# A change to a kernel

A Trainium2 kernel in raw Bass. Each change is traced through the code before it is run; then its result is given, and at the end why.

## The inputs

The reference program's inputs, by name, type and shape:

~~~text
L0_attn_x: float32 [2, 1024, 256]
L0_attn_wq: float32 [256, 256]
L0_attn_wk: float32 [256, 256]
L0_attn_wv: float32 [256, 256]
L0_attn_wo: float32 [256, 256]
L0_attn_fq1_w: float32 [16, 16]
L0_attn_fq1_b: float32 [16]
L0_attn_fq2_w: float32 [16, 16]
L0_attn_fq2_b: float32 [16]
L0_attn_fk1_w: float32 [16, 16]
L0_attn_fk1_b: float32 [16]
L0_attn_fk2_w: float32 [16, 16]
L0_attn_fk2_b: float32 [16]
L0_attn_norm_w: float32 [16]
L0_ffn_ln1_w: float32 [256]
L0_ffn_wq: float32 [256, 2048]
L0_ffn_wk: float32 [256, 512]
L0_ffn_wv: float32 [256, 512]
L0_ffn_wo: float32 [2048, 256]
L0_ffn_ln2_w: float32 [256]
L0_ffn_gate_w: float32 [256, 8]
L0_ffn_w1: float32 [8, 256, 1024]
L0_ffn_w2: float32 [8, 1024, 256]
L0_ffn_w3: float32 [8, 256, 1024]
~~~

## The kernel

This version passes the check below. Parts that the changes do not touch are left out, as marked.

~~~python
from contextlib import ExitStack
import concourse.bass as bass
from concourse import mybir
F32 = mybir.dt.float32
F32R = mybir.dt.float32r
BF16 = mybir.dt.bfloat16
U32 = mybir.dt.uint32
ALU = mybir.AluOpType
ACT = mybir.ActivationFunctionType
AX = mybir.AxisListType
P = 128
D = 256
KB = D // P
BATCH, SEQ = 2, 1024
NT = BATCH * SEQ // P
TB = SEQ // P
DK = 16
HB = P // DK
NH, NKV, DH = 32, 8, 64
G = NH // NKV
E, F = 8, 1024
FB = F // P
TOPK = 2
NS = TOPK * NT + E - 1
UR = 3
assert NS % UR == 0
RUN = NS // UR
HALF = SEQ // 2
PAIRS = TB * (TB + 1) // 2
EPS = 1e-5
# ... lines 31 to 64 stand in the diff
        def sb(name, shape, dt=F32):
            return ctx.enter_context(nc.sbuf_tensor(name, shape, dt))
        def wait_alone(engine, sem, value):
            value = engine.to_reg(value)
            engine.wait_ge(S("constants_ready"), NCONST)
# ... lines 70 to 75 stand in the diff
            return x[:].rearrange("p (b t) -> p b t", b=BATCH)[:, :, 1:TB] if part else x[:].rearrange("p (b t) -> p b t", b=BATCH)[:, :, 0:1]
        sems = {}
        def S(name):
            if name not in sems:
                sems[name] = ctx.enter_context(nc.semaphore(name))
            return sems[name]
        bank = [ctx.enter_context(nc.psum_tensor(f"bank{i}", [P, 512], F32)) for i in range(4)]
        wide = ctx.enter_context(nc.psum_tensor("wide", [P, 4, 512], F32))
        x_all = sb("x_all", [P, NT, D])
        acc = sb("acc", [P, NT, D])
        rT_all = sb("rT_all", [P, KB, NT * P])
        wo2 = sb("wo2", [P, NKV, 2, D])
        ident = sb("ident", [P, P])
        identb = sb("identb", [P, P], BF16)
        tri = sb("tri", [P, P])
        above = sb("above", [P, P], BF16)
# ... lines 92 to 94 left out
        arena = sb("arena", [P, UR * 3 * KB * F])
        def part(at, n, pattern, **dims):
            return arena[:, at:at + n].rearrange(pattern, **dims)
# ... lines 98 to 116 left out
        at = 10 * KB * D
        n = KB * BATCH * HB * P
        qx = part(at, n, "p (k b h c) -> p k b h c", k=KB, b=BATCH, h=HB)
        sm = part(at + n, n, "p (k b h c) -> p k b h c", k=KB, b=BATCH, h=HB)
        vp = part(at + 2 * n, BATCH * 2 * D, "p (b j c e) -> p b j c e", b=BATCH, c=4, e=DK)
        vpad = part(at + 2 * n, BATCH * 2 * D, "p (b k j r e) -> p b k j r e", b=BATCH, k=KB, r=2, e=2 * DK)
        spare = wo2[:].rearrange("p g j d -> p (g j d)")
# ... lines 124 to 162 stand in the diff
        hrstd = sb("hrstd", [P, NT])
        hmean = sb("hmean", [P, NT, 2])
        stf = sb("stf", [P, NT, 6])
        hT = part(0, KB * NT * P, "p (k n) -> p k n", k=KB)
        squares = part(KB * NT * P, NT * D, "p (t d) -> p t d", t=NT)
# ... lines 168 to 178 left out
        place = sb("place", [P, E, NT])
# ... lines 180 to 208 left out
        block = ctx.enter_context(nc.Block())
        @block.sync
        def _(sp):
            for n, w in enumerate(("fq1", "fq2", "fk1", "fk2")):
                sp.dma_start(small[:, n * DK:(n + 1) * DK], a[f"L0_attn_{w}_w"].rearrange("e d -> d e"), allow_slow_non_contiguous=True).then_inc(S("small_loaded"), 16)
            for n, w in enumerate(("fq1_b", "fq2_b", "fk1_b", "fk2_b", "norm_w")):
                sp.dma_start(small[:, 4 * DK + n:4 * DK + n + 1], a[f"L0_attn_{w}"].rearrange("(e o) -> e o", o=1)).then_inc(S("small_loaded"), 16)
            for n, w in enumerate(("wq", "wk", "wv", "wo")):
                sp.dma_start(wnat[:, n], a[f"L0_attn_{w}"].rearrange("(k p) d -> p k d", p=P)).then_inc(S("wnat_loaded"), 16)
            for t, w in ((ln1, "ln1_w"), (ln2, "ln2_w")):
                for k in range(KB):
                    sp.dma_start(t[:, k:k + 1], a[f"L0_ffn_{w}"][k * P:(k + 1) * P].rearrange("(e o) -> e o", o=1)).then_inc(S("ln_loaded"), 16)
            sp.dma_start(gate[:], a["L0_ffn_gate_w"].rearrange("(k p) e -> p k e", p=P)).then_inc(S("ln_loaded"), 16)
            wo_v = a["L0_ffn_wo"].rearrange("(g u j d) n -> u d g j n", g=NKV, u=2, j=2)
            wq_v = a["L0_ffn_wq"].rearrange("(k p) n -> p k n", p=P)
# ... lines 224 to 242 stand in the diff
            xs_v = xs.rearrange("(s p) d -> p s d", p=P)
            sp.wait_ge(S("slots_known"), 1)
            with sp.Fori(0, NS // UR) as it:
                for u in range(UR):
                    sp.wait_ge(S(f"slot_done{u}"), it)
                    slot = it + u * RUN
                    e = sp.value_load(slotei[0:1, bass.ds(slot, 1)], min_val=0, max_val=E - 1)
                    fresh = sp.value_load(freshi[0:1, bass.ds(slot, 1)], min_val=0, max_val=1)
                    sp.dma_start(w1_e[u], w1_v[:, bass.ds(e, 1)].rearrange("p o k f -> p (o k) f"), cond=fresh != 0).then_inc(S(f"w1_loaded{u}"), 16)
                    sp.dma_start(w3_e[u], w3_v[:, bass.ds(e, 1)].rearrange("p o k f -> p (o k) f"), cond=fresh != 0).then_inc(S(f"w3_loaded{u}"), 16)
                    sp.dma_start(w2_e[u], w2_v[:, bass.ds(e, 1)].rearrange("p o f d -> p (o f) d"), cond=fresh != 0).then_inc(S(f"w2_loaded{u}"), 16)
                    sp.wait_ge(S("xs_scattered"), 16 * TOPK * NT)
                    sp.dma_start(xs_sb[u], xs_v[:, bass.ds(slot, 1)].rearrange("p o d -> p (o d)")).then_inc(S(f"xs_loaded{u}"), 16)
            sp.wait_ge(S("slot_done0"), NS // UR)
            sp.dma_start(xs_sb[0], xs_v[:, NS - 1]).then_inc(S("xs_loaded0"), 16)
            out_v = out.rearrange("b (t p) d -> p (b t) d", p=P)
            for i in range(NT):
                sp.wait_ge(S("out_ready"), i + 1)
                sp.dma_start(out_v[:, i:i + 1], x_all[:, i:i + 1]).then_inc(S("stored"), 16)
            sp.wait_ge(S("stored"), 16 * NT)
        @block.gpsimd
        def _(gp):
            nc.gpsimd.memset(ident[:], 0.0).then_inc(S("constants_ready"), 1)
            nc.gpsimd.memset(tri[:], 1.0).then_inc(S("constants_ready"), 1)
            nc.gpsimd.memset(above[:], 0.0).then_inc(S("constants_ready"), 1)
# ... lines 268 to 281 left out
            gp.wait_ge(S("constants_ready"), 14)
# ... lines 283 to 292 left out
            gp.wait_ge(S("constants_ready"), 20)
            nc.gpsimd.affine_select(out=headmask[:], in_=headmask[:], compare_op=ALU.is_ge, fill=0.0, base=DK - 1,
                                    pattern=[[DK, HB]], channel_multiplier=-1).then_inc(S("constants_ready"), 1)
            nc.gpsimd.tensor_copy(identb[:], ident[:]).then_inc(S("constants_ready"), 1)
            nc.gpsimd.tensor_copy(rep[:], ident[0:DK, 0:DK].rearrange("p (o e) -> p o e", o=1).to_broadcast([DK, HB, DK])).then_inc(S("constants_ready"), 1)
            nc.gpsimd.memset(vp[:], 0.0).then_inc(S("constants_ready"), 1)
            nc.gpsimd.memset(state[:], 0.0).then_inc(S("constants_ready"), 1)
            gp.wait_ge(S("constants_ready"), NCONST - 1)
            nc.gpsimd.tensor_scalar(bd[:], headmask[:].rearrange("p (h o) -> p h o", o=1).to_broadcast([P, HB, DK]), 1.0 / DK, None, ALU.mult).then_inc(S("constants_ready"), 1)
            def power(i, n, dst, src, asked, given):
                gp.wait_ge(S(asked), i + 1)
                nc.gpsimd.tensor_tensor(dst, src, neghalf[:].to_broadcast([P, n]), ALU.pow).then_inc(S(given), 1)
            def x_power(part):
                gp.wait_ge(S("ve_x"), part + 1)
                dst = x_part(hrstd, part)
                nc.gpsimd.tensor_tensor(dst, x_part(hve, part), neghalf[:].rearrange("p (o t) -> p o t", o=1).to_broadcast(dst.shape), ALU.pow).then_inc(S("rstd_x"), 1)
            x_power(0)
            def pair_step(s, front, back):
                if front:
                    gp.wait_ge(S("qT_ready"), s + 1)
                    if front and back:
                        gp.wait_ge(S("scores1"), 4 * s)
                    for b in range(BATCH):
                        nc.gpsimd.tensor_tensor(qx[:, 0, b], qT[:, 0, b:b + 1, :].to_broadcast([P, HB, P]),
                                                headmask[:].rearrange("p (h o) -> p h o", o=1).to_broadcast([P, HB, P]),
                                                ALU.mult).then_inc(S("qx0_ready"), 1)
                if back:
                    for name in ("ao", "x1", "y"):
                        power(s - 1, BATCH, rstd[:], ve[:], "ve_" + name, "rstd_" + name)
            pair_step(0, True, False)
            x_power(1)
            with gp.Fori(1, TB) as s:
                pair_step(s, True, True)
# ... lines 326 to 345 stand in the diff
            gp.wait_ge(S("xs_zeroed"), 16)
            for t in range(NT):
                for k in range(TOPK):
                    nc.gpsimd.indirect_dma_start(out=xs, out_offset=bass.IndirectOffsetOnAxis(ap=rowi[:, k, t:t + 1], axis=0),
                                                 in_=t_all[:, t], in_offset=None).then_inc(S("xs_scattered"), 16)
            ys_v = ys.rearrange("(s p) d -> p s d", p=P)
            with gp.Fori(0, NS // UR) as it:
                for u in range(UR):
                    gp.wait_ge(S(f"y_ready{u}"), it + 1)
                    gp.dma_start(ys_v[:, bass.ds(it + u * RUN, 1)].rearrange("p o d -> p (o d)"), y_sb[u][:]).then_inc(S(f"ys_stored{u}"), 16)
            for u in range(UR):
                gp.wait_ge(S(f"ys_stored{u}"), 16 * (NS // UR))
            for t in range(NT):
                for k in range(TOPK):
                    nc.gpsimd.indirect_dma_start(out=yg[:, t, k], out_offset=None, in_=ys,
                                                 in_offset=bass.IndirectOffsetOnAxis(ap=rowi[:, k, t:t + 1], axis=0)).then_inc(S(f"gathered{t // 4}"), 16)
        @block.scalar
        def _(act):
            act.dma_start(x_all[:], a["L0_attn_x"].rearrange("b (t p) d -> p (b t) d", p=P)).then_inc(S("x_loaded"), 16)
            act.wait_ge(S("small_psum"), 1)
            nc.scalar.copy(smallr[:], bank[3][:, 4 * DK:4 * DK + 5]).then_inc(S("smallr_ready"), 1)
            act.wait_ge(S("smallr_ready"), 1)
            nc.scalar.activation(fbias_q[:], smallr[:, 0:1], ACT.Copy, scale=DK ** -0.5).then_inc(S("fbias_q_ready"), 1)
            act.wait_ge(S("fbias_q_ready"), 1)
            act.wait_ge(S("wT_psum"), 1)
            nc.scalar.copy(wvT, bank[2][:].rearrange("p (k d) -> p k d", k=KB)).then_inc(S("wT_ready"), 1)
            act.wait_ge(S("wT_psum"), 2)
            nc.scalar.activation(woT, bank[3][:].rearrange("p (k d) -> p k d", k=KB), ACT.Copy, scale=normw).then_inc(S("wT_ready"), 1)
            for n in range(4):
                act.wait_ge(S("wfeat_psum"), n + 1)
                nc.scalar.copy(wfeat[:, n], wide[:, n, :].rearrange("p (k d) -> p k d", k=KB)).then_inc(S("wfeat_ready"), 1)
            def whole(x):
                return x.rearrange("p k b c -> p (k b c)")
            def pair_step(s, front, back):
                if front:
# ... lines 381 to 383 left out
                    nc.scalar.copy(whole(xnT[:]), bank[3][:]).then_inc(S("xnT_ready"), 1)
# ... lines 385 to 394 left out
                if back:
# ... lines 396 to 398 left out
                    nc.scalar.activation(oms[:], bank[3][:], ACT.Sqrt, bias=eps[:, 0:1]).then_inc(S("oms_ready"), 1)
                if front:
# ... lines 401 to 403 left out
                    nc.scalar.activation(whole(k1s), bank[0][:], ACT.Identity, bias=fbias[:, 2:3]).then_inc(S("k1_ready"), 1)
# ... lines 405 to 417 left out
                    nc.scalar.copy(whole(ktok), bank[1][:]).then_inc(S("ktok_ready"), 1)
                if back:
# ... lines 420 to 433 left out
                    for k in range(KB):
                        ins = nc.scalar.activation(rT_all[:, k].rearrange("p (b t c) -> p b t c", b=BATCH, t=TB)[:, :, bass.ds(s - 1, 1)].rearrange("p b o c -> p b (o c)"),
                                                   bank[1][:, k * BATCH * P:(k + 1) * BATCH * P].rearrange("p (b c) -> p b c", b=BATCH), ACT.Copy, scale=ln1[:, k:k + 1])
                    ins.then_inc(S("rT_ready"), 1)
            act.wait_ge(S("constants_ready"), NCONST)
            nc.scalar.activation(junk[:, 0, 0:1], eps[:], ACT.Sqrt).then_inc(S("sqrt_loaded"), 1)
            act.wait_ge(S("sqrt_loaded"), 1)
            act.wait_ge(S("ln_loaded"), 16 * (2 * KB + 1))
            pair_step(0, True, False)
# ... lines 443 to 487 stand in the diff
                nc.scalar.copy(hT[:, 0, t * 4 * P:(t + 1) * 4 * P], turned_bank(t, 0)).then_inc(S("hT0_ready"), 1)
            for i in range(NT):
                ins = nc.scalar.activation(squares[:, i], acc[:, i], ACT.Square, accum_out=hss[:, i:i + 1])
            ins.then_inc(S("hss_ready"), 1)
            act.wait_ge(S("glog_ready"), 1)
            nc.scalar.activation(glog[:], glog[:], ACT.Exp).then_inc(S("gexp_ready"), 1)
            for i in range(NT):
                ins = nc.scalar.activation(t_all[:, i], acc[:, i], ACT.Copy, scale=hrstd[:, i:i + 1])
# ... lines 496 to 502 left out
            with act.Fori(0, NS // UR) as it:
                for u in range(UR):
                    slot = it * UR + u
                    for half in range(2):
                        act.wait_ge(S("up_psum"), slot * 2 + half + 1)
                        act.wait_ge(S("gated_ready"), slot * 2)
                        nc.scalar.activation(relu[half], wide[:, half, :], ACT.Relu).then_inc(S("relu_ready"), 1)
# ... lines 510 to 512 left out
                    nc.scalar.copy(y_sb[u][:], bank[u][:, 0:D]).then_inc(S(f"y_ready{u}"), 1)
            for quarter in range(4):
                cols = slice(quarter * (NT // 4), (quarter + 1) * (NT // 4))
                act.wait_ge(S("mean_f"), quarter + 1)
                nc.scalar.activation(hve[:, cols], hmean[:, cols, 1], ACT.Sqrt, bias=eps[:, 0:1]).then_inc(S("std_f"), 1)
        @block.vector
        def _(v):
# ... lines 520 to 554 left out
            def pair_step(s, front, back):
# ... lines 556 to 586 left out
                if front:
                    v.wait_ge(S("k1_ready"), s + 1)
                    v.wait_ge(S("k2_psum"), s + 1)
                    nc.vector.scalar_tensor_tensor(out=whole(kT), in0=bank[1][:], scalar=fbias[:, 3:4], in1=whole(k1s),
                                                   op0=ALU.add, op1=ALU.mult).then_inc(S("kT_ready"), 1)
# ... lines 592 to 596 left out
                if back:
# ... lines 598 to 602 left out
                    nc.vector.tensor_tensor(xb, xb, aon[:], ALU.add).then_inc(S("x1_ready"), 1)
# ... lines 604 to 614 left out
                if back:
                    v.wait_ge(S("yss_ready"), s)
                    nc.vector.tensor_scalar(ve[:], ysum[:], 1.0 / D, EPS, ALU.mult, ALU.add).then_inc(S("ve_y"), 1)
                if front:
                    mask(2)
                if front:
# ... lines 621 to 623 left out
                    nc.vector.tensor_tensor(kvt.rearrange("p k b (h e) -> p (k b) h e", h=HB),
                                            bank[2][:].rearrange("p (k h e) -> p k h e", k=KB * BATCH, h=HB),
                                            headmask[:].rearrange("p (o h q) -> p o h q", o=1, q=1).to_broadcast([P, KB * BATCH, HB, DK]),
                                            ALU.mult).then_inc(S("kvt_ready"), 1)
                if front:
                    mask(3)
            def whole(x):
                return x.rearrange("p k b c -> p (k b c)")
            pair_step(0, True, False)
            v.wait_ge(S("rstd_x"), 2)
            with v.Fori(1, TB) as s:
# ... lines 635 to 695 stand in the diff
                nc.vector.tensor_copy(hT[:, 1, t * 4 * P:(t + 1) * 4 * P], turned_bank(t, 1)).then_inc(S("hT1_ready"), 1)
            v.wait_ge(S("hss_ready"), 1)
            nc.vector.tensor_scalar(hve[:], hss[:], 1.0 / D, EPS, ALU.mult, ALU.add).then_inc(S("ve_h"), 1)
            v.wait_ge(S("rstd_h"), 1)
            steps = [0]
# ... lines 701 to 710 left out
            nc.vector.tensor_tensor(glog[:], glog[:], over_experts(gmax[:]), ALU.subtract).then_inc(S("glog_ready"), 1)
# ... lines 712 to 793 left out
        def _(pe):
            mm = nc.tensor.matmul
# ... lines 796 to 814 left out
            def pair_step(s, front, back):
# ... lines 816 to 826 left out
                def score(half):
                    k, b = half // 2, half % 2
                    pe.wait_ge(S("qx0_ready" if k == 0 else "qx1_ready"), 2 * s + b + 1 if k == 0 else s + 1)
                    if back or half >= 2:
                        pe.wait_ge(S("sm_ready"), 4 * s + half - 1)
                    for j in range(2):
                        ins = mm(wide[:, 2 * b + j, :], kT[:, k, b], qx[:, k, b, j * 4:(j + 1) * 4].rearrange("p h c -> p (h c)"), start=True, stop=True)
                    ins.then_inc(S("scores1"), 1)
                def output(k):
                    for b in range(BATCH):
                        for m in range(3):
                            for j in range(4):
                                dst = bank[2][j * 32:(j + 1) * 32, (k * BATCH + b) * P:(k * BATCH + b + 1) * P]
# ... lines 840 to 866 left out
                if back:
                    pe.wait_ge(S("osq_ready"), s)
                    mm(bank[3][:], bd[:].rearrange("p h e -> p (h e)"), osq.rearrange("p k b c -> p (k b c)"), start=True, stop=True).then_inc(S("oms_psum"), 1)
# ... lines 870 to 893 left out
                if front:
# ... lines 895 to 908 left out
                    score(3)
                if back:
                    pe.wait_ge(S("r_ready"), s)
                    if front:
                        pe.wait_ge(S("ktok_ready"), s + 1)
                    turn(bank[1], lambda k, b: rn[:, b, k * P:(k + 1) * P], "rT_psum")
            pair_step(0, True, False)
            with pe.Fori(1, TB) as s:
# ... lines 917 to 1015 stand in the diff
                    for q in range(4):
                        ins = nc.tensor.transpose(turned_bank(t, k)[:, q * P:(q + 1) * P], acc[:, 4 * t + q, k * P:(k + 1) * P], ident[:])
                    ins.then_inc(S("hT_psum"), 1)
            pe.wait_ge(S("gate_ready"), 1)
# ... lines 1020 to 1027 left out
            mm(bank[1][:, 0:E * NT], ones[:], picked[:].rearrange("p e t -> p (e t)"), start=True, stop=True).then_inc(S("ranks_psum"), 1)
# ... lines 1029 to 1075 left out
~~~

## The check

Each version is built for the chip and then run in the instruction-level simulator with its race detector on. The run must end, and the outputs must be finite and agree with the reference within bounds. A version can fail by a data race, a semaphore race, a deadlock, NaN or inf, wrong values, a read of memory that it has not written, or a refusal by the build. The simulator fills memory that was never written with NaN and refuses most reads of bytes that still belong to an earlier tile. The race detector takes semaphore waits and drains, with what follows from them, as order. Queue order serves between TensorE's matmuls and transposes, except in the row-tile case below; on another engine it does not order a compute instruction's write after an earlier compute instruction's read, whatever the distance. It also counts as data races, when nothing orders them, two engines on one PSUM bank and 32-partition quadrant, reads included; two matmuls from different row tiles of one tiling mode into one bank and quadrant; and two Pool instructions in which different Q7 cores both read or both write the same 16 partitions, the cores being counted from each operand's start partition. A wait on an engine's compute instruction covers its earlier compute instructions. Most reads of SBUF or PSUM bytes last written under another tensor's name are refused, padding included.

## Change 1, to the kernel above

~~~diff
--- before.py
+++ after.py
@@ -31,34 +31,26 @@
 MASKED = -1e30
 NCONST = 26
 ROUTED = 13
-LAG = 2
-def rounds():
-    order, waiting = [], []
-    for ct in range(TB + 2):
-        for h in range(G):
-            tile, part = (ct - 1, h - 1) if h else (ct - 2, G - 1)
-            live = 0 <= tile < TB
-            turned = [(tile, m) for m in range((tile + 1) * part // G, (tile + 1) * (part + 1) // G)] if live else []
-            weighed = []
-            for block in turned:
-                waiting.append(block)
-                if len(waiting) > LAG:
-                    weighed.append((block, waiting.pop(0)))
-            if part == G - 1:
-                weighed += [(None, block) for block in waiting]
-                waiting = []
-            done = [t for _, (t, m) in weighed if m == t]
-            order.append(((ct, h) if ct < TB else None, turned, weighed, done))
-    complete = [x[3] for x in order]
-    return [(*x, late, later) for x, late, later in zip(order, [[]] + complete, [[], []] + complete)]
-SECOND_HALF = {1: 0, 4: 1, 7: 2}
-NEXT_FIRST_HALF = {G * TB + 1: 0, G * TB + 2: 1, G * TB + 3: 2}
-VALUES = 5
-PROJECTION_BANKS = [[0, 1, 3], [1, 3, 1]]
-def evacuates(j):
-    return "vector" if j % 4 == 3 and j >= 2 * PAIRS // 3 else "scalar"
-def pair(ct, m):
-    return ct * (ct + 1) // 2 + m
+NSEQ = NKV * BATCH
+TILES = NSEQ * TB
+PLACES = {(0, "a"): "V1", (0, "b"): "H0", (1, "a"): "H1", (1, "b"): "H2", (2, "a"): "F0", (2, "b"): "F1", (3, "a"): "F2", (3, "b"): "V2"}
+def item_at(t, place):
+    n, ct = divmod(t, TB)
+    name = PLACES.get((ct, place))
+    if n >= NSEQ or name is None or (name[0] == "F" and n + 1 == NSEQ):
+        return None
+    if name[0] == "V":
+        return n, "V", int(name[1]) - 1
+    return (n, int(name[1]), 1) if name[0] == "H" else (n + 1, int(name[1]), 0)
+ITEMS = [(0, i, 0) for i in range(3)] + [x for t in range(TILES) for x in (item_at(t, "a"), item_at(t, "b")) if x]
+def blocks_before(t):
+    n, ct = divmod(t, TB)
+    return n * PAIRS + ct * (ct + 1) // 2
+def third(t, p):
+    blocks = t % TB + 1
+    return range(blocks * p // 3, blocks * (p + 1) // 3)
+def place_in_half(n, half):
+    return 2 * HALF if half else n % 2 * HALF
 def build(nc, a, out):
     ctx = ExitStack()
     with ctx:
@@ -70,6 +62,10 @@
             engine.wait_ge(sem, value)
         def turned_bank(t, k):
             return wide[:, 2 * t + k, :] if t < 2 else bank[2 * (t - 2) + k][:]
+        def item_bank(item):
+            return wide[:, 1 + 2 * (ITEMS.index(item) % 2), :]
+        def score_bank(h):
+            return wide[:, 2 * (h % 2):2 * (h % 2) + 2, :].rearrange("p a b -> p (a b)")
         def x_pairs(x, s):
             return x[:].rearrange("p (b t) d -> p b t d", b=BATCH)[:, :, bass.ds(s, 1)].rearrange("p b o d -> p b (o d)")
         def x_part(x, part):
@@ -124,39 +120,44 @@
         def pair_tile(i):
             n = KB * BATCH * P
             return spare[:, i * n:(i + 1) * n].rearrange("p (k b c) -> p k b c", k=KB, b=BATCH)
-        xn = sb("xn", [P, BATCH, D])
-        xnT = sb("xnT", [P, KB, BATCH, P])
+        at = 14336
+        def stage1(i):
+            n = KB * BATCH * P
+            return arena[:, at + i * n:at + (i + 1) * n]
+        xn = stage1(0).rearrange("p (b d) -> p b d", b=BATCH)
+        xnT = stage1(1).rearrange("p (k b c) -> p k b c", k=KB, b=BATCH)
         q1s = pair_tile(0)
         k1s = pair_tile(1)
         qT = pair_tile(2)
         kT = pair_tile(3)
         ktok = pair_tile(4)
         kvt = pair_tile(7)
-        state = sb("state", [P, KB, BATCH, P])
+        state = stage1(2).rearrange("p (k b c) -> p k b c", k=KB, b=BATCH)
         osq = pair_tile(5)
-        orstd = sb("orstd", [P, KB * BATCH * P])
-        oms = sb("oms", [P, KB * BATCH * P])
+        orstd = stage1(3)
+        oms = stage1(4)
         onT = pair_tile(6)
         st6 = sb("st6", [P, BATCH, 6])
         mv = sb("mv", [P, BATCH, 2])
         ve = sb("ve", [P, BATCH])
         rstd = sb("rstd", [P, BATCH])
-        aon = sb("aon", [P, BATCH, D])
-        rn = sb("rn", [P, BATCH, D])
+        aon = stage1(5).rearrange("p (b d) -> p b d", b=BATCH)
+        rn = stage1(6).rearrange("p (b d) -> p b d", b=BATCH)
         ysum = sb("ysum", [P, BATCH])
-        junk = sb("junk", [P, BATCH, D])
-        wq_g = sb("wq_g", [P, KB, G * DH])
-        wkv_g = sb("wkv_g", [P, KB, 2 * DH])
-        khi = sb("khi", [P, SEQ], F32R)
-        qhl = sb("qhl", [P, G, SEQ], F32R)
-        klo = sb("klo", [P, SEQ], F32R)
+        junk = stage1(7).rearrange("p (b d) -> p b d", b=BATCH)
+        wq_g = sb("wq_g", [P, 2, KB, G * DH])
+        wkv_g = sb("wkv_g", [P, 2, KB, 2 * DH])
+        khi = sb("khi", [P, 3 * HALF], F32R)
+        klo = sb("klo", [P, 3 * HALF], F32R)
+        qhl = sb("qhl", [P, G, 3 * HALF], F32R)
         vT = sb("vT", [DH, SEQ])
-        vt = sb("vt", [P, TB, DH])
-        probs = [part(i * G * SEQ, G * SEQ, "p (h m) -> p h m", h=G) for i in range(3)]
-        nmax = sb("nmax", [P, 3, G])
-        rsum = sb("rsum", [P, 3, G])
-        rinv = sb("rinv", [P, 3, G])
-        pT = [part(3 * G * SEQ + i * G * P, G * P, "p (o c) -> p (o c)", o=1) for i in range(4)]
+        vt = sb("vt", [P, 2, TB, DH])
+        probs = [part(i * G * SEQ, G * SEQ, "p (h m) -> p h m", h=G) for i in range(2)]
+        nmax = sb("nmax", [P, 2, G])
+        rsum = sb("rsum", [P, 2, G])
+        rinv = sb("rinv", [P, 2, G])
+        pT = [[part(2 * G * SEQ + (i * TB + m) * G * P, G * P, "p (o c) -> p (o c)", o=1) for m in range(TB)] for i in range(2)]
+        turned = [bank[0], bank[1], bank[3]]
         oT = sb("oT", [P, 2, P])
         hss = sb("hss", [P, NT])
         hve = sb("hve", [P, NT])
@@ -224,19 +225,18 @@
             wk_v = a["L0_ffn_wk"].rearrange("(k p) n -> p k n", p=P)
             wv_v = a["L0_ffn_wv"].rearrange("(k p) n -> p k n", p=P)
             def load_group(g):
-                sp.dma_start(wq_g[:], wq_v[:, :, bass.ds(g * (G * DH), G * DH)]).then_inc(S("wq_loaded"), 16)
-                sp.dma_start(wkv_g[:, :, 0:DH], wk_v[:, :, bass.ds(g * DH, DH)]).then_inc(S("wk_loaded"), 16)
-                sp.dma_start(wkv_g[:, :, DH:2 * DH], wv_v[:, :, bass.ds(g * DH, DH)]).then_inc(S("wv_loaded"), 16)
+                sp.dma_start(wq_g[:, g % 2], wq_v[:, :, g * (G * DH):(g + 1) * (G * DH)]).then_inc(S("wq_loaded"), 16)
+                sp.dma_start(wkv_g[:, g % 2, :, 0:DH], wk_v[:, :, g * DH:(g + 1) * DH]).then_inc(S("wk_loaded"), 16)
+                sp.dma_start(wkv_g[:, g % 2, :, DH:2 * DH], wv_v[:, :, g * DH:(g + 1) * DH]).then_inc(S("wv_loaded"), 16)
             load_group(0)
+            load_group(1)
             sp.wait_ge(S("rT_ready"), TB)
             for u in range(2):
                 for g in range(NKV):
                     sp.dma_start(wo2[u * DH:(u + 1) * DH, g], wo_v[u][:, g]).then_inc(S("wo2_loaded"), 16)
-            with sp.Fori(1, NKV) as g:
-                sp.wait_ge(S("projected"), g * (6 * BATCH))
+            for g in range(2, NKV):
+                sp.wait_ge(S("projected"), 6 * BATCH * (g - 1))
                 load_group(g)
-            sp.wait_ge(S("projected"), NKV * 6 * BATCH)
-            load_group(NKV - 1)
             w1_v = a["L0_ffn_w1"].rearrange("e (k p) f -> p e k f", p=P)
             w3_v = a["L0_ffn_w3"].rearrange("e (k p) f -> p e k f", p=P)
             w2_v = a["L0_ffn_w2"].rearrange("e (f p) d -> p e f d", p=P)
@@ -326,20 +326,19 @@
             pair_step(TB, False, True)
             gp.dma_start(xs.rearrange("(s p) d -> p s d", p=P), zeros[:].rearrange("p (o d) -> p o d", o=1).to_broadcast([P, NS, D])).then_inc(S("xs_zeroed"), 16)
             def double(n, half):
-                cols = slice(half * HALF, (half + 1) * HALF)
-                wait_alone(gp, S("khi_ready"), n * 2 + half + 1)
-                if not (type(n) is int and n == half == 0):
-                    wait_alone(gp, S("k_doubled"), n * 2 + half)
+                i = n * 2 + half
+                cols = slice(place_in_half(n, half), place_in_half(n, half) + HALF)
+                gp.wait_ge(S("khi_ready"), i + 1)
+                if i:
+                    gp.wait_ge(S("k_doubled"), i)
                 nc.gpsimd.tensor_copy(khi[DH:P, cols], khi[0:DH, cols]).then_inc(S("khi_doubled"), 1)
-                wait_alone(gp, S("khi_doubled"), n * 2 + half + 1)
-                wait_alone(gp, S("klo_ready"), n * 2 + half + 1)
+                gp.wait_ge(S("khi_doubled"), i + 1)
+                gp.wait_ge(S("klo_ready"), i + 1)
                 nc.gpsimd.tensor_copy(klo[DH:P, cols], klo[0:DH, cols]).then_inc(S("k_doubled"), 1)
-            double(0, 0)
-            with gp.Fori(0, NKV) as g:
-                for b in range(BATCH):
-                    double(g * BATCH + b, 1)
-                    double(g * BATCH + b + 1, 0)
-            gp.wait_ge(S("k_doubled"), 2 * NKV * BATCH + 1)
+            for n in range(NSEQ):
+                for half in range(2):
+                    double(n, half)
+            gp.wait_ge(S("k_doubled"), 2 * NSEQ)
             power(0, NT, hrstd[:], hve[:], "ve_h", "rstd_h")
             gp.wait_ge(S("t_ready"), 1)
             gp.wait_ge(S("rows_known"), 1)
@@ -443,45 +442,57 @@
             with act.Fori(1, TB) as s:
                 pair_step(s, True, True)
             pair_step(TB, False, True)
-            def evacuate(n, half, i):
-                cols = slice(half * HALF, (half + 1) * HALF)
-                src = wide[:, PROJECTION_BANKS[half][i], :]
+            def evacuate(item):
+                n, i, half = item
+                if i == "V":
+                    return
+                at = place_in_half(n, half)
+                src = item_bank(item)
                 act.wait_ge(S("projected"), n * 6 + half * 3 + i + 1)
                 if i == 0:
-                    nc.scalar.copy(khi[0:DH, cols], src[0:DH]).then_inc(S("khi_ready"), 1)
-                    nc.scalar.copy(vT[:, cols], src[DH:P]).then_inc(S("vT_ready"), 1)
+                    nc.scalar.copy(khi[0:DH, at:at + HALF], src[0:DH]).then_inc(S("khi_ready"), 1)
+                    nc.scalar.copy(vT[:, half * HALF:(half + 1) * HALF], src[DH:P]).then_inc(S("vT_ready"), 1)
                 else:
                     for u in range(2):
-                        ins = nc.scalar.activation(qhl[0:DH, 2 * (i - 1) + u, cols], src[u * DH:(u + 1) * DH], ACT.Copy, scale=DH ** -0.5)
+                        ins = nc.scalar.activation(qhl[0:DH, 2 * (i - 1) + u, at:at + HALF], src[u * DH:(u + 1) * DH], ACT.Copy, scale=DH ** -0.5)
                     ins.then_inc(S("qhi_ready"), 1)
+            def exponent(t, h):
+                w = (t % TB + 1) * P
+                act.wait_ge(S("nmax_ready"), G * t + h + 1)
+                nc.scalar.activation(probs[t % 2][:, h, 0:w], score_bank(h)[:, 0:w], ACT.Exp, bias=nmax[:, t % 2, h:h + 1],
+                                     accum_out=rsum[:, t % 2, h:h + 1]).then_inc(S("exp_done"), 1)
+            def evacuate_part(t, p):
+                for m in third(t, p):
+                    j = blocks_before(t) + m
+                    act.wait_ge(S("pT_psum"), j + 1)
+                    nc.scalar.copy(pT[t % 2][m], turned[j % 3][:]).then_inc(S("pT_ready"), 1)
             nc.scalar.activation(junk[:, 0, 0:1], eps[:], ACT.Exp).then_inc(S("exp_loaded"), 1)
             act.wait_ge(S("exp_loaded"), 1)
             for i in range(3):
-                evacuate(0, 0, i)
-            with act.Fori(0, NKV) as g:
-                for b in range(BATCH):
-                    n = g * BATCH + b
-                    for r, (score, turned, weighed, complete, project, add) in enumerate(rounds()):
-                        if r - 1 in NEXT_FIRST_HALF:
-                            evacuate(n + 1, 0, NEXT_FIRST_HALF[r - 1])
-                        for ct, m in turned:
-                            j = pair(ct, m)
-                            if evacuates(j) == "scalar":
-                                act.wait_ge(S("pT_psum"), n * PAIRS + j + 1)
-                                nc.scalar.copy(pT[j % 4], bank[j % 2][:]).then_inc(S("pT_odd" if j % 2 else "pT_even"), 1)
-                        if score:
-                            ct, h = score
-                            w = (ct + 1) * P
-                            act.wait_ge(S("nmax_ready"), n * (TB * G) + ct * G + h + 1)
-                            nc.scalar.activation(probs[ct % 3][:, h, 0:w],
-                                                 wide[:, 2 * (h % 2):2 * (h % 2) + 2, :].rearrange("p a b -> p (a b)")[:, 0:w],
-                                                 ACT.Exp, bias=nmax[:, ct % 3, h:h + 1],
-                                                 accum_out=rsum[:, ct % 3, h:h + 1]).then_inc(S("exp_done"), 1)
-                        if r - 1 in SECOND_HALF:
-                            evacuate(n, 1, SECOND_HALF[r - 1])
-                        for ct in complete:
-                            act.wait_ge(S("o2_psum"), n * TB + ct + 1)
-                            nc.scalar.copy(oT[:], bank[2][:, 0:2 * P].rearrange("p (j c) -> p j c", j=2)).then_inc(S("oT_ready"), 1)
+                evacuate((0, i, 0))
+            for t in range(TILES + 2):
+                scored, turning, weighing = t < TILES, 1 <= t <= TILES, t >= 2
+                if t and item_at(t - 1, "b"):
+                    evacuate(item_at(t - 1, "b"))
+                if scored:
+                    exponent(t, 0)
+                if weighing:
+                    act.wait_ge(S("o2_psum"), t - 1)
+                    nc.scalar.copy(oT[:], bank[2][:, 0:2 * P].rearrange("p (j c) -> p j c", j=2)).then_inc(S("oT_ready"), 1)
+                if turning:
+                    evacuate_part(t - 1, 0)
+                if scored:
+                    exponent(t, 1)
+                if item_at(t, "a"):
+                    evacuate(item_at(t, "a"))
+                if turning:
+                    evacuate_part(t - 1, 1)
+                if scored:
+                    exponent(t, 2)
+                if turning:
+                    evacuate_part(t - 1, 2)
+                if scored:
+                    exponent(t, 3)
             act.wait_ge(S("acc_done"), BATCH * NKV * TB)
             for t in range(NT // 4):
                 act.wait_ge(S("hT_psum"), 2 * t + 1)
@@ -635,61 +646,64 @@
                 pair_step(s, True, True)
             pair_step(TB, False, True)
             v.wait_ge(S("rT_psum"), TB)
-            def low_part(n, half, i):
-                cols = slice(half * HALF, (half + 1) * HALF)
-                src = wide[:, PROJECTION_BANKS[half][i], :]
-                if i == 0:
+            def low_part(item):
+                n, i, half = item
+                src = item_bank(item)
+                at = 0 if i == "V" else place_in_half(n, half)
+                if i == "V":
+                    v.wait_ge(S("v2_psum"), 2 * n + half + 1)
+                    nc.vector.tensor_copy(vt[:, n % 2, half * TB // 2:(half + 1) * TB // 2], src[:, 0:TB // 2 * DH].rearrange("p (t d) -> p t d", d=DH)).then_inc(S("v2_ready"), 1)
+                elif i == 0:
                     v.wait_ge(S("khi_ready"), n * 2 + half + 1)
                     v.wait_ge(S("vT_ready"), n * 2 + half + 1)
-                    nc.vector.tensor_tensor(klo[0:DH, cols], src[0:DH], khi[0:DH, cols].bitcast(F32), ALU.subtract).then_inc(S("klo_ready"), 1)
+                    nc.vector.tensor_tensor(klo[0:DH, at:at + HALF], src[0:DH], khi[0:DH, at:at + HALF].bitcast(F32), ALU.subtract).then_inc(S("klo_ready"), 1)
                 else:
                     v.wait_ge(S("qhi_ready"), n * 4 + half * 2 + i)
                     for u in range(2):
                         h = 2 * (i - 1) + u
-                        ins = nc.vector.scalar_tensor_tensor(out=qhl[DH:P, h, cols], in0=src[u * DH:(u + 1) * DH], scalar=DH ** -0.5,
-                                                             in1=qhl[0:DH, h, cols].bitcast(F32), op0=ALU.mult, op1=ALU.subtract)
+                        ins = nc.vector.scalar_tensor_tensor(out=qhl[DH:P, h, at:at + HALF], in0=src[u * DH:(u + 1) * DH], scalar=DH ** -0.5,
+                                                             in1=qhl[0:DH, h, at:at + HALF].bitcast(F32), op0=ALU.mult, op1=ALU.subtract)
                     ins.then_inc(S("qlo_ready"), 1)
+            def maximum(t, h):
+                w = (t % TB + 1) * P
+                v.wait_ge(S("scores2"), G * t + h + 1)
+                nc.vector.tensor_reduce(nmax[:, t % 2, h:h + 1], score_bank(h)[:, 0:w], AX.X, ALU.max, negate=True).then_inc(S("nmax_ready"), 1)
+            def normalise(t, h):
+                c, w = G * t + h, (t % TB + 1) * P
+                v.wait_ge(S("exp_done"), c + 1)
+                nc.vector.reciprocal(rinv[:, t % 2, h:h + 1], rsum[:, t % 2, h:h + 1]).then_inc(S("rinv_ready"), 1)
+                v.wait_ge(S("rinv_ready"), c + 1)
+                nc.vector.tensor_scalar(probs[t % 2][:, h, 0:w], probs[t % 2][:, h, 0:w], rinv[:, t % 2, h:h + 1], None,
+                                        ALU.mult).then_inc(S("probs_ready"), 1)
             for i in range(3):
-                low_part(0, 0, i)
-            with v.Fori(0, NKV) as g:
-                for b in range(BATCH):
-                    n = g * BATCH + b
-                    def normalise(ct, h):
-                        c = ct * G + h
-                        w = (ct + 1) * P
-                        v.wait_ge(S("exp_done"), n * (TB * G) + c + 1)
-                        nc.vector.reciprocal(rinv[:, ct % 3, h:h + 1], rsum[:, ct % 3, h:h + 1]).then_inc(S("rinv_ready"), 1)
-                        v.wait_ge(S("rinv_ready"), n * (TB * G) + c + 1)
-                        nc.vector.tensor_scalar(probs[ct % 3][:, h, 0:w], probs[ct % 3][:, h, 0:w],
-                                                rinv[:, ct % 3, h:h + 1], None, ALU.mult).then_inc(S("probs_ready"), 1)
-                    last = None
-                    for r, (score, turned, weighed, complete, project, add) in enumerate(rounds()):
-                        if score:
-                            ct, h = score
-                            w = (ct + 1) * P
-                            v.wait_ge(S("scores2"), n * (TB * G) + ct * G + h + 1)
-                            nc.vector.tensor_reduce(nmax[:, ct % 3, h:h + 1],
-                                                    wide[:, 2 * (h % 2):2 * (h % 2) + 2, :].rearrange("p a b -> p (a b)")[:, 0:w],
-                                                    AX.X, ALU.max, negate=True).then_inc(S("nmax_ready"), 1)
-                        for ct, m in turned:
-                            j = pair(ct, m)
-                            if evacuates(j) == "vector":
-                                v.wait_ge(S("pT_psum"), n * PAIRS + j + 1)
-                                nc.vector.tensor_copy(pT[j % 4], bank[1][:]).then_inc(S("pT_odd"), 1)
-                        if last:
-                            normalise(*last)
-                        last = score
-                        if r - 2 in SECOND_HALF:
-                            low_part(n, 1, SECOND_HALF[r - 2])
-                        if r - 1 in NEXT_FIRST_HALF:
-                            low_part(n + 1, 0, NEXT_FIRST_HALF[r - 1])
-                        if r == VALUES:
-                            v.wait_ge(S("v2_psum"), n + 1)
-                            nc.vector.tensor_copy(vt[:], bank[3][:].rearrange("p (t d) -> p t d", t=TB)).then_inc(S("v2_ready"), 1)
-                        for ct in add:
-                            v.wait_ge(S("proj2"), n * TB + ct + 1)
-                            at = acc[:, b * TB + ct]
-                            nc.vector.tensor_tensor(at, bank[3][:, 0:D], at, ALU.add).then_inc(S("acc_done"), 1)
+                low_part((0, i, 0))
+            for t in range(TILES + 2):
+                scored, weighing = t < TILES, t >= 2
+                late = item_at(t - 1, "b") if t else None
+                if late and late[1] == "V":
+                    low_part(late)
+                if scored:
+                    maximum(t, 0)
+                if late and late[1] != "V":
+                    low_part(late)
+                if 1 <= t <= TILES:
+                    normalise(t - 1, 3)
+                if scored:
+                    maximum(t, 1)
+                    normalise(t, 0)
+                    maximum(t, 2)
+                if item_at(t, "a"):
+                    low_part(item_at(t, "a"))
+                if scored:
+                    normalise(t, 1)
+                if weighing:
+                    n, ct = divmod(t - 2, TB)
+                    v.wait_ge(S("proj2"), t - 1)
+                    at = acc[:, n % BATCH * TB + ct]
+                    nc.vector.tensor_tensor(at, bank[2][:, 2 * P:2 * P + D], at, ALU.add).then_inc(S("acc_done"), 1)
+                if scored:
+                    maximum(t, 3)
+                    normalise(t, 2)
             v.wait_ge(S("acc_done"), BATCH * NKV * TB)
             for t in range(NT // 4):
                 v.wait_ge(S("hT_psum"), 2 * t + 2)
@@ -917,99 +931,117 @@
                 pair_step(s, True, True)
             pair_step(TB, False, True)
             pe.wait_ge(S("rT_ready"), TB)
-            def project_in(n, half, i, b):
-                to = wide[:, PROJECTION_BANKS[half][i], :]
-                if half:
-                    pe.wait_ge(S("klo_ready" if i == 2 else "qlo_ready"), 2 * n + 2 if i == 2 else 4 * n + i + 1)
+            def wait_taken(item):
+                n, i, half = item
+                if i == "V":
+                    pe.wait_ge(S("v2_ready"), 2 * n + half + 1)
+                elif i == 0:
+                    pe.wait_ge(S("klo_ready"), 2 * n + half + 1)
+                else:
+                    pe.wait_ge(S("qlo_ready"), 4 * n + 2 * half + i)
+            def project(item):
+                n, i, half = item
+                before = ITEMS.index(item) - 2
+                if before >= 0:
+                    wait_taken(ITEMS[before])
+                to = item_bank(item)
+                if i == "V":
+                    pe.wait_ge(S("vT_ready"), 2 * n + half + 1)
+                    for x in range(TB // 2):
+                        cols = (half * TB // 2 + x) * P
+                        ins = nc.tensor.transpose(to[:, x * DH:(x + 1) * DH], vT[:, cols:cols + P], ident[0:DH, 0:DH])
+                    ins.then_inc(S("v2_psum"), 1)
+                    return
+                g, b = divmod(n, BATCH)
+                if half == i == b == 0:
+                    for name in ("wq_loaded", "wk_loaded", "wv_loaded"):
+                        pe.wait_ge(S(name), 16 * (g + 1))
                 for k in range(KB):
-                    w = wkv_g[:, k] if i == 0 else wq_g[:, k, (i - 1) * P:i * P]
+                    w = wkv_g[:, g % 2, k] if i == 0 else wq_g[:, g % 2, k, (i - 1) * P:i * P]
                     at = b * SEQ + half * HALF
                     ins = mm(to, w, rT_all[:, k, at:at + HALF], start=(k == 0), stop=(k == KB - 1))
                 ins.then_inc(S("projected"), 1)
-            for name in ("wq_loaded", "wk_loaded", "wv_loaded"):
-                pe.wait_ge(S(name), 16)
+            def score(t, h):
+                n, ct = divmod(t, TB)
+                c = G * t + h
+                if ct == 0 and h == 0:
+                    pe.wait_ge(S("k_doubled"), n * 2 + 1)
+                    pe.wait_ge(S("qlo_ready"), n * 4 + 1)
+                if ct == 0 and h == 2:
+                    pe.wait_ge(S("qlo_ready"), n * 4 + 2)
+                if ct == TB // 2 and h == 0:
+                    pe.wait_ge(S("k_doubled"), n * 2 + 2)
+                    pe.wait_ge(S("qlo_ready"), n * 4 + 4)
+                    for item in [x for x in ITEMS if x == (n, "V", 1) or x == (n + 1, 2, 0)]:
+                        wait_taken(item)
+                if c >= 2:
+                    pe.wait_ge(S("exp_done"), c - 1)
+                w = (ct + 1) * P
+                at = place_in_half(n, ct >= TB // 2) + ct % (TB // 2) * P
+                q = qhl[:, h, at:at + P]
+                for half in range(1 if w <= HALF else 2):
+                    lo, cols = place_in_half(n, half), min(w - half * HALF, HALF)
+                    dst = wide[:, 2 * (h % 2) + half, 0:cols]
+                    mm(dst, q, khi[:, lo:lo + cols], start=True, stop=False)
+                    if half * HALF + cols == w:
+                        mm(dst[:, cols - P:cols], identb[:], above[:], start=False, stop=False)
+                    ins = mm(dst, q, klo[:, lo:lo + cols], start=False, stop=True)
+                ins.then_inc(S("scores2"), 1)
+            def turn_part(t, p):
+                for m in third(t, p):
+                    j = blocks_before(t) + m
+                    if j >= 3:
+                        pe.wait_ge(S("pT_ready"), j - 2)
+                    if m == 0:
+                        pe.wait_ge(S("probs_ready"), G * (t + 1))
+                    for h in range(G):
+                        ins = nc.tensor.transpose(turned[j % 3][:, h * P:(h + 1) * P], probs[t % 2][:, h, m * P:(m + 1) * P], ident[:])
+                    ins.then_inc(S("pT_psum"), 1)
+            def values(t):
+                n, ct = divmod(t, TB)
+                if t:
+                    pe.wait_ge(S("acc_done"), t)
+                for m in range(ct + 1):
+                    pe.wait_ge(S("pT_ready"), blocks_before(t) + m + 1)
+                    if m == ct and ct % (TB // 2) == 0:
+                        pe.wait_ge(S("v2_ready"), 2 * n + 1 + ct // (TB // 2))
+                    for u in range(2):
+                        ins = mm(bank[2][u * DH:(u + 1) * DH, 0:2 * P], vt[:, n % 2, m], pT[t % 2][m][:, u * 2 * P:(u + 1) * 2 * P],
+                                 start=(m == 0), stop=(m == ct))
+                ins.then_inc(S("o2_psum"), 1)
+            def project_out(t):
+                if t == 0:
+                    pe.wait_ge(S("wo2_loaded"), 16 * 2 * NKV)
+                pe.wait_ge(S("oT_ready"), t + 1)
+                for j in range(2):
+                    ins = mm(bank[2][:, 2 * P:2 * P + D], oT[:, j], wo2[:, t // (BATCH * TB), j], start=(j == 0), stop=(j == 1))
+                ins.then_inc(S("proj2"), 1)
             for i in range(3):
-                project_in(0, 0, i, 0)
-            with pe.Fori(0, NKV) as g:
-                for b in range(BATCH):
-                    n = g * BATCH + b
-                    def score(ct, h):
-                        c = ct * G + h
-                        if c == 0:
-                            pe.wait_ge(S("k_doubled"), n * 2 + 1)
-                            pe.wait_ge(S("qlo_ready"), n * 4 + 1)
-                        if c == 1:
-                            pe.wait_ge(S("qlo_ready"), n * 4 + 2)
-                        if c == TB // 2 * G:
-                            pe.wait_ge(S("k_doubled"), n * 2 + 2)
-                            pe.wait_ge(S("qlo_ready"), n * 4 + 4)
-                        if c >= 2:
-                            pe.wait_ge(S("exp_done"), n * (TB * G) + c - 1)
-                        w = (ct + 1) * P
-                        for lo in range(0, w, 512):
-                            hi = min(w, lo + 512)
-                            dst = wide[:, 2 * (h % 2) + lo // 512, 0:hi - lo]
-                            q = qhl[:, h, ct * P:(ct + 1) * P]
-                            mm(dst, q, khi[:, lo:hi], start=True, stop=False)
-                            if hi == w:
-                                mm(dst[:, w - P - lo:w - lo], identb[:], above[:], start=False, stop=False)
-                            ins = mm(dst, q, klo[:, lo:hi], start=False, stop=True)
-                        ins.then_inc(S("scores2"), 1)
-                    def weigh(ct, m):
-                        j = pair(ct, m)
-                        pe.wait_ge(S("pT_odd" if j % 2 else "pT_even"), n * (PAIRS // 2) + j // 2)
-                        if m == 0:
-                            pe.wait_ge(S("probs_ready"), n * (TB * G) + (ct + 1) * G)
-                        for h in range(G):
-                            ins = nc.tensor.transpose(bank[j % 2][:, h * P:(h + 1) * P], probs[ct % 3][:, h, m * P:(m + 1) * P], ident[:])
-                        ins.then_inc(S("pT_psum"), 1)
-                    def values(ct, m):
-                        j = pair(ct, m)
-                        pe.wait_ge(S("pT_odd" if j % 2 else "pT_even"), n * (PAIRS // 2) + j // 2 + 1)
-                        if ct == 0:
-                            pe.wait_ge(S("v2_ready"), n + 1)
-                        if m == 0:
-                            pe.wait_ge(S("oT_ready"), n * TB + ct)
-                        for u in range(2):
-                            ins = mm(bank[2][u * DH:(u + 1) * DH, 0:2 * P], vt[:, m], pT[j % 4][:, u * 2 * P:(u + 1) * 2 * P],
-                                     start=(m == 0), stop=(m == ct))
-                        if m == ct:
-                            ins.then_inc(S("o2_psum"), 1)
-                    for r, (score_, turned, weighed, complete, project, add) in enumerate(rounds()):
-                        if score_:
-                            score(*score_)
-                        if r in SECOND_HALF:
-                            project_in(n, 1, SECOND_HALF[r], b)
-                        if r in NEXT_FIRST_HALF:
-                            if NEXT_FIRST_HALF[r] == 0:
-                                pe.wait_ge(S("exp_done"), (n + 1) * (TB * G))
-                                if b == BATCH - 1:
-                                    for name in ("wq_loaded", "wk_loaded", "wv_loaded"):
-                                        pe.wait_ge(S(name), 16 * g + 32)
-                            project_in(n + 1, 0, NEXT_FIRST_HALF[r], (b + 1) % BATCH)
-                        if r == VALUES:
-                            wait_alone(pe, S("vT_ready"), n * 2 + 2)
-                            wait_alone(pe, S("acc_done"), n * TB)
-                            for t in range(TB):
-                                ins = nc.tensor.transpose(bank[3][:, t * DH:(t + 1) * DH], vT[:, t * P:(t + 1) * P], ident[0:DH, 0:DH])
-                            ins.then_inc(S("v2_psum"), 1)
-                        after = dict(weighed)
-                        for block_ in turned:
-                            weigh(*block_)
-                            if block_ in after:
-                                values(*after[block_])
-                        for turned_, block_ in weighed:
-                            if turned_ is None:
-                                values(*block_)
-                        for ct in project:
-                            pe.wait_ge(S("oT_ready"), n * TB + ct + 1)
-                            pe.wait_ge(S("acc_done"), n * TB + ct)
-                            if ct == 0:
-                                pe.wait_ge(S("wo2_loaded"), 16 * 2 * NKV)
-                                pe.wait_ge(S("v2_ready"), n + 1)
-                            for j in range(2):
-                                ins = mm(bank[3][:, 0:D], oT[:, j], wo2[:, bass.ds(g, 1), j].rearrange("p o d -> p (o d)"), start=(j == 0), stop=(j == 1))
-                            ins.then_inc(S("proj2"), 1)
+                project((0, i, 0))
+            for t in range(TILES + 2):
+                scored, turning, weighing = t < TILES, 1 <= t <= TILES, t >= 2
+                if scored:
+                    score(t, 0)
+                if weighing:
+                    values(t - 2)
+                if scored:
+                    score(t, 1)
+                if turning:
+                    turn_part(t - 1, 0)
+                if item_at(t, "a"):
+                    project(item_at(t, "a"))
+                if scored:
+                    score(t, 2)
+                if turning:
+                    turn_part(t - 1, 1)
+                if weighing:
+                    project_out(t - 2)
+                if scored:
+                    score(t, 3)
+                if turning:
+                    turn_part(t - 1, 2)
+                if item_at(t, "b"):
+                    project(item_at(t, "b"))
             pe.wait_ge(S("acc_done"), BATCH * NKV * TB)
             for t in range(NT // 4):
                 for k in range(KB):
~~~

### Trace

1. The hunks in diff order.
   - Helpers: `rounds` gives way to `ITEMS`, `item_at`, `third`, `blocks_before`, `place_in_half`.
   - `item_bank` takes wide banks 1/3, and `score_bank` takes 0-1 or 2-3.
   - Eight stage-one tiles move into `arena`. `wq_g`, `wkv_g`, `vt` get two buffers, and `khi`, `klo`, `qhl` get three halves. `probs` becomes 2, `pT` 2x8, `turned` banks 0, 1, 3.
   - sync: `load_group(0)`, `load_group(1)`, then groups 2..7 behind `projected`; semaphores `wq_loaded`, `wk_loaded`, `wv_loaded`.
   - Pool: `double` unrolled over 16 sequences (`khi_ready`, `khi_doubled`, `klo_ready`, `k_doubled`).
   - ACT, DVE, PE: flat loops over `TILES + 2` (`projected`, `v2_psum`, `v2_ready`, `pT_psum`, `pT_ready`, `o2_psum`, `proj2`, `acc_done`).

2. Arena layout. The size is 3*3*2*1024 = 18432 floats. `vp` ends at 5120+4096+4096+1024 = 14336, where `stage1(0)` begins; `stage1(7)` ends at 18432. `probs` takes 0..8192 and `pT` 8192..16384, so `pT[1][4..7]` covers `xn`, `xnT`, `state`, `orstd`. Could a stage-one reader still be live? ACT first writes there at tile 5, after `pT_psum` from PE, whose queue passed every stage-one matmul; DVE's stage-one work precedes `nmax_ready`, on which ACT also waits. It is one tensor name throughout. Closed. Left-out lines may place other things in the arena; nothing printed does so above 14336.

3. SBUF size. Eight 2 KiB tiles leave (-16 KiB). Weights add 3 KiB, the three K/Q tensors 2+2+8 KiB, `vt` 2 KiB. Net growth is about 1 KiB, and the whole total cannot be formed.

4. Item banks. Indices 0,1,2 use banks 1,3,1; for sequence 0, V1 is 3 (bank 3), H0 1, H1 3, H2 1, F0 3, F1 1, F2 3, V2 1. Eight per sequence keep the parity; the last sequence has V2 at index 127, bank 3. Does a two-bank score overwrite an item? `if ct == TB // 2 and h == 0` waits for V2 and F2 taken; `project` of V2 waited for F1 taken. In the last sequence, `qlo_ready` at 4n+4 covers H2. V1 at ct=0 follows `score(t, 1)`, whose wait `exp_done >= 4t` covers the previous tile's h=3 read of bank 3. ACT and DVE reads of one item are serial, through `khi_ready` with `vT_ready`, or `qhi_ready`. No bank clash here.

5. Counts. `projected` reaches n*6+half*3+i+1 in the order F0-F2, H0-H2. `qlo_ready` gives 4n+1..4n+4 and `v2_psum` 2n+1, 2n+2; all match their waits. `vT` half 0 is rewritten by F0(n+1) only after a `projected` that PE issued behind V1(n). `khi` half 0 alternates 0/512 and half 1 sits at 1024; sequence n-1's scores precede H0(n) on PE. Pool's `double` counts 2n+half+1, in production order. These agree.

6. Turn and weigh, tile t=7: 8 blocks split 2, 3, 3. The transpose into `turned[j % 3]` waits `pT_ready >= j-2`, which is block j-3 evacuated. `pT[t % 2][m]` is rewritten behind `pT_psum`, which PE issued after `values(t-2)`. `rinv` reuse on DVE is ordered through `exp_done`, whose ACT instruction waited on a later `nmax_ready`. Bank 2: `values` waits `acc_done`, ACT reads after `o2_psum`, `project_out` waits `oT_ready`, and DVE reads after `proj2`; `start=True` there clears bits only after the value sums are complete. No clash.

7. Deadlock question. At iteration t, PE's `values(t-2)` needs `acc_done` t-2, which DVE gives in iteration t-1 before `maximum(t-1, 3)`. `turn_part(t-1, 0)` needs `probs_ready` 4t, from `normalise(t-1, 3)` after `maximum(t, 0)`, whose score is already issued. ACT's `o2_psum` at t-1 comes from `values(t-2)`, before `score(t, 1)`. At t=0, t=1 and the two drain trips the guards drop the missing partners. No cycle appears.

8. Weight loads. The lines are `load_group(0)` / `load_group(1)`, with `.then_inc(S("wq_loaded"), 16)` in each, and on PE `pe.wait_ge(S(name), 16 * (g + 1))`. For g=0 the wait is `>= 16`. Is anything between the two loads? The sync queue has no wait between them. The removed code issued group 1 only after `sp.wait_ge(S("projected"), g * (6 * BATCH))` with g=1, that is, after PE had passed its wait for 16. So formerly one load per semaphore was in flight; now two are, from the start. Either load's 16, or a mix of the two, satisfies `wq_loaded >= 16`; `wk_loaded` and `wv_loaded` behave alike.

9. Does queue order help? The Trainium skill on DMA (Bandwidth & Descriptors) says that completion is not FIFO per issuing engine, that two DMAs in flight sharing one semaphore can let the wait pass before the first has landed, and that each in-flight slot should have its own semaphore. Both loads go through SP, so nothing orders their increments. Does PE wait on something later that would imply it? No: `rT_ready` >= TB comes from ACT and says nothing of the loads. `load_group(2)` waits for `projected >= 12`, and PE's wait of 32 for group 1 comes afterwards, at F0 of n=2; so load 2 can also be in flight by then. The ambiguity recurs for each later group.

10. Other DMA semaphores as a contrast. `wo2_loaded` is awaited at its total, 16 * 2 * NKV; `w1_loaded{u}` has a `slot_done` wait between its loads. Those have no partial wait over two flights.

11. Weighing. Arena reuse, banks, counts and loop order close. The weight semaphores do not: on every schedule the wait for 16 has two unordered candidates for its increments, before the first projection matmul. The same hole leaves the read of `wq_g[:, 0]` unordered with its load, but the cause, and the first thing met, is the ambiguous wait. The forecast is a semaphore race on `wq_loaded` and its companions.

Verdict before the run: it fails with a semaphore race (chance of passing: 10 in 100).

### Result

The version failed with a semaphore race.

~~~text
SemaphoreRace: PE (I-8319) waits for semaphore $103 wq_loaded >= 16, which can be met by SP (I-70) (incremented it to 16) and also by SP (I-73) (incremented it to 32): on hardware the wait may pass after either.
~~~

## Trying a fix

Steps 8 and 9 hold. PE (I-8319) waits for `wq_loaded >= 16`; SP (I-70) and SP (I-73) are the `wq_g` loads of groups 0 and 1. Each weight tensor needs one semaphore per buffer `g % 2`, which keeps both loads early and splits their counts.

~~~diff
--- before.py
+++ after.py
@@ -226,7 +226,7 @@
             wv_v = a["L0_ffn_wv"].rearrange("(k p) n -> p k n", p=P)
             def load_group(g):
-                sp.dma_start(wq_g[:, g % 2], wq_v[:, :, g * (G * DH):(g + 1) * (G * DH)]).then_inc(S("wq_loaded"), 16)
-                sp.dma_start(wkv_g[:, g % 2, :, 0:DH], wk_v[:, :, g * DH:(g + 1) * DH]).then_inc(S("wk_loaded"), 16)
-                sp.dma_start(wkv_g[:, g % 2, :, DH:2 * DH], wv_v[:, :, g * DH:(g + 1) * DH]).then_inc(S("wv_loaded"), 16)
+                sp.dma_start(wq_g[:, g % 2], wq_v[:, :, g * (G * DH):(g + 1) * (G * DH)]).then_inc(S(f"wq_loaded{g % 2}"), 16)
+                sp.dma_start(wkv_g[:, g % 2, :, 0:DH], wk_v[:, :, g * DH:(g + 1) * DH]).then_inc(S(f"wk_loaded{g % 2}"), 16)
+                sp.dma_start(wkv_g[:, g % 2, :, DH:2 * DH], wv_v[:, :, g * DH:(g + 1) * DH]).then_inc(S(f"wv_loaded{g % 2}"), 16)
             load_group(0)
             load_group(1)
@@ -956,5 +956,5 @@
                 if half == i == b == 0:
                     for name in ("wq_loaded", "wk_loaded", "wv_loaded"):
-                        pe.wait_ge(S(name), 16 * (g + 1))
+                        pe.wait_ge(S(f"{name}{g % 2}"), 16 * (g // 2 + 1))
                 for k in range(KB):
                     w = wkv_g[:, g % 2, k] if i == 0 else wq_g[:, g % 2, k, (i - 1) * P:i * P]
~~~

Group g and group g + 2 share a semaphore. The second load is issued only behind `projected >= 12 * (g + 1)`, which follows PE's wait for group g, so each wait has one candidate: counts 16, 32, 48, 64 per buffer. Three more semaphores are needed, and a left-out line could use an old name, which is unlikely. The remaining risk is a second fault behind the first in the unrolled loops; banks and counts appear closed. Chance of passing: 84 in 100.

The patched version passed the check.

The run confirms that the weight waits pass the race detector and that no second fault shows under the check; the patched version was not run on a chip. The patch cures the fault. Both early loads and the double buffers stay, at the price of three more semaphores. The `wk_loaded` and `wv_loaded` pairs were mended along with `wq_loaded`, and no run tested those hunks alone. The forecast's word on left-out uses of the old names was a guess.

## Why change 1 failed

The deciding rule is the check's: a wait must not have two unordered candidates for the increments that meet it. The Trainium skill on DMA gives the ground for it: completion is not FIFO per issuing engine.

Before the change, the group 1 load waited for `projected` to reach 12, which PE posted only after its wait for 16.

A chip could be harmed: the first projection could multiply weights not yet landed.

The trace in hindsight. Step 8 decided it, setting the two adjacent loads against the wait for 16; step 9 added the skill's rule. One claim in step 9 is too wide: "The ambiguity recurs for each later group". Groups 2 to 6 do have a next load possibly in flight beside their own at their wait. Group 7's wait is 16 * 8 = 128, the total of all eight loads, so nothing else can meet it. The try's opening words that steps 8 and 9 hold are too wide by that one claim. The recurrence itself was not run, since the run stopped at the first wait. The patched version, which differs only in these names and counts, supports the closures of steps 2 to 7 as far as the check reaches. Step 2 noted that left-out lines may place other things in the arena.

To carry over. When a change prefetches a second DMA into another buffer, check whether both loads still increment one semaphore while a consumer waits for the first load's count. Such a wait is safe if the loads have separate semaphores, or if the second load's increment is ordered after the wait or after the first load's increments. A wait for the total of all the loads, as on `wo2_loaded`, may share one semaphore.
